# Peeling the first trip of the expert block pipeline's pair loops on the scalar, vector and tensor engines

A Trainium2 kernel in raw Bass, reviewed for correctness before it was run.

## The reference

~~~python
import numpy as np
import jax
import jax.numpy as jnp
def _softmax(x, axis=-1):
    return jax.nn.softmax(x, axis=axis)
def _gelu(x):
    return jax.nn.gelu(x, approximate=True)
def _silu(x):
    return jax.nn.silu(x)
def _sigmoid(x):
    return jax.nn.sigmoid(x)
def _layernorm(x, axis=-1, eps=1e-05):
    m = jnp.mean(x, axis=axis, keepdims=True)
    v = jnp.var(x, axis=axis, keepdims=True)
    return (x - m) / jnp.sqrt(v + eps)
def _scatter_add(tgt, idx, src, axis=0):
    return tgt.at[idx].add(src)
def _segment_sum(src, seg, n):
    return jax.ops.segment_sum(src, seg, n)
kernel_name = 'mk_hybrid_d1_jaxref_r8_8b538b'
def setup_inputs(seed: int=0):
    np.random.seed(seed)
    _w = jnp.asarray
    def _L0_attn_a_setup():
        import jax, jax.numpy as jnp
        import numpy as np
        B, T, C = (8, 256, 128)
        key = jax.random.key(seed)
        ks = jax.random.split(key, 5)
        x = jax.random.normal(ks[0], (B, T, C), dtype=jnp.float32)
        Wq = jax.random.normal(ks[1], (C, C), dtype=jnp.float32) * 0.01
        Wk = jax.random.normal(ks[2], (C, C), dtype=jnp.float32) * 0.01
        Wv = jax.random.normal(ks[3], (C, C), dtype=jnp.float32) * 0.01
        Wo = jax.random.normal(ks[4], (C, C), dtype=jnp.float32) * 0.01
        bo = jnp.zeros((C,), dtype=jnp.float32)
        return {'x': x, 'Wq': Wq, 'Wk': Wk, 'Wv': Wv, 'Wo': Wo, 'bo': bo}
    _L0_attn_a_in = _L0_attn_a_setup()
    def _L0_attn_b_setup():
        import jax, jax.numpy as jnp
        import numpy as np
        D_MODEL = 128
        N_HEADS = 16
        D_K = D_MODEL // N_HEADS
        key = jax.random.key(seed)
        ks = jax.random.split(key, 11)
        s = 1.0 / np.sqrt(D_MODEL)
        x = jax.random.normal(ks[0], (2, 256, D_MODEL), dtype=jnp.float32)
        Wq = jax.random.uniform(ks[1], (D_MODEL, D_MODEL), jnp.float32, -s, s)
        bq = jax.random.uniform(ks[2], (D_MODEL,), jnp.float32, -s, s)
        Wk = jax.random.uniform(ks[3], (D_MODEL, D_MODEL), jnp.float32, -s, s)
        bk = jax.random.uniform(ks[4], (D_MODEL,), jnp.float32, -s, s)
        Wv = jax.random.uniform(ks[5], (D_MODEL, D_MODEL), jnp.float32, -s, s)
        bv = jax.random.uniform(ks[6], (D_MODEL,), jnp.float32, -s, s)
        Wo = jax.random.uniform(ks[7], (D_MODEL, D_MODEL), jnp.float32, -s, s)
        bo = jax.random.uniform(ks[8], (D_MODEL,), jnp.float32, -s, s)
        gamma = jnp.ones((D_MODEL,), jnp.float32)
        beta = jnp.zeros((D_MODEL,), jnp.float32)
        return {'x': x, 'Wq': Wq, 'bq': bq, 'Wk': Wk, 'bk': bk, 'Wv': Wv, 'bv': bv, 'Wo': Wo, 'bo': bo, 'gamma': gamma, 'beta': beta}
    _L0_attn_b_in = _L0_attn_b_setup()
    def _L0_ffn_setup():
        import jax, jax.numpy as jnp
        import numpy as np
        B, S, DIM, FFN, E = (4, 256, 128, 512, 8)
        key = jax.random.key(seed)
        k0, k1, k2, k3 = jax.random.split(key, 4)
        scale = 0.02
        return {'hidden_states': jax.random.normal(k0, (B, S, DIM), jnp.float32), 'router_w': jax.random.normal(k1, (DIM, E), jnp.float32) * scale, 'router_b': jnp.zeros((E,), jnp.float32), 'w1': jax.random.normal(k2, (E, DIM, 2 * FFN), jnp.float32) * scale, 'w2': jax.random.normal(k3, (E, FFN, DIM), jnp.float32) * scale}
    _L0_ffn_in = _L0_ffn_setup()
    _d = {'L0_attn_a_x': _L0_attn_a_in['x'], 'L0_attn_a_Wq': _L0_attn_a_in['Wq'], 'L0_attn_a_Wk': _L0_attn_a_in['Wk'], 'L0_attn_a_Wv': _L0_attn_a_in['Wv'], 'L0_attn_a_Wo': _L0_attn_a_in['Wo'], 'L0_attn_a_bo': _L0_attn_a_in['bo'], 'L0_attn_b_Wq': _L0_attn_b_in['Wq'], 'L0_attn_b_bq': _L0_attn_b_in['bq'], 'L0_attn_b_Wk': _L0_attn_b_in['Wk'], 'L0_attn_b_bk': _L0_attn_b_in['bk'], 'L0_attn_b_Wv': _L0_attn_b_in['Wv'], 'L0_attn_b_bv': _L0_attn_b_in['bv'], 'L0_attn_b_Wo': _L0_attn_b_in['Wo'], 'L0_attn_b_bo': _L0_attn_b_in['bo'], 'L0_attn_b_gamma': _L0_attn_b_in['gamma'], 'L0_attn_b_beta': _L0_attn_b_in['beta'], 'L0_ffn_router_w': _L0_ffn_in['router_w'], 'L0_ffn_router_b': _L0_ffn_in['router_b'], 'L0_ffn_w1': _L0_ffn_in['w1'], 'L0_ffn_w2': _L0_ffn_in['w2']}
    _x0 = _d['L0_attn_a_x']
    _d['L0_attn_a_x'] = jax.random.normal(jax.random.fold_in(jax.random.key(seed), 1), (2, 1024, 128), dtype=_x0.dtype)
    del _x0
    return _d
def reference(L0_attn_a_x, L0_attn_a_Wq, L0_attn_a_Wk, L0_attn_a_Wv, L0_attn_a_Wo, L0_attn_a_bo, L0_attn_b_Wq, L0_attn_b_bq, L0_attn_b_Wk, L0_attn_b_bk, L0_attn_b_Wv, L0_attn_b_bv, L0_attn_b_Wo, L0_attn_b_bo, L0_attn_b_gamma, L0_attn_b_beta, L0_ffn_router_w, L0_ffn_router_b, L0_ffn_w1, L0_ffn_w2):
    def _L0_attn_a_ref(x, Wq, Wk, Wv, Wo, bo):
        import jax, jax.numpy as jnp
        import numpy as np
        B, T, C = (8, 256, 128)
        Bn, Tn, Cn = x.shape
        q = jnp.einsum('btc,dc->btd', x, Wq) * 0.1
        k = jnp.einsum('btc,dc->btd', x, Wk) * 0.1
        v = jnp.einsum('btc,dc->btd', x, Wv)
        att = jnp.einsum('bqd,bkd->bqk', q, k)
        rows = jnp.arange(Tn)
        mask = (rows[:, None] >= rows[None, :]).astype(x.dtype)
        att = att * mask - (1.0 - mask)
        att = att / (jnp.sum(att, axis=-1, keepdims=True) + 1e-05)
        y = jnp.einsum('bqk,bkd->bqd', att, v)
        y = jnp.einsum('btc,dc->btd', y, Wo) + bo
        return y
    def _L0_attn_b_ref(x, Wq, bq, Wk, bk, Wv, bv, Wo, bo, gamma, beta):
        import jax, jax.numpy as jnp
        import numpy as np
        D_MODEL = 128
        N_HEADS = 16
        D_K = D_MODEL // N_HEADS
        B, S, D = x.shape
        q = (x @ Wq + bq).reshape(B, S, N_HEADS, D_K).transpose(0, 2, 1, 3)
        k = (x @ Wk + bk).reshape(B, S, N_HEADS, D_K).transpose(0, 2, 1, 3)
        v = (x @ Wv + bv).reshape(B, S, N_HEADS, D_K).transpose(0, 2, 1, 3)
        scale = 1.0 / jnp.sqrt(jnp.float32(D_K))
        scores = jnp.einsum('bhqd,bhkd->bhqk', q, k) * scale
        attn = jax.nn.softmax(scores, axis=-1)
        context = jnp.einsum('bhqk,bhkd->bhqd', attn, v)
        context = context.transpose(0, 2, 1, 3).reshape(B, S, D)
        output = context @ Wo + bo
        y = x + output
        mu = jnp.mean(y, axis=-1, keepdims=True)
        var = jnp.mean(jnp.square(y - mu), axis=-1, keepdims=True)
        return (y - mu) * jax.lax.rsqrt(var + 1e-05) * gamma + beta
    def _L0_ffn_ref(hidden_states, router_w, router_b, w1, w2):
        import jax, jax.numpy as jnp
        import numpy as np
        B, S, DIM, FFN, E = (4, 256, 128, 512, 8)
        b, s, d = hidden_states.shape
        x = hidden_states.reshape(-1, d)
        logits = x @ router_w + router_b
        route = jax.nn.softmax(logits, axis=1)
        max_prob = jnp.max(route, axis=1, keepdims=True)
        max_ind = jnp.argmax(route, axis=1)
        out = jnp.zeros_like(x)
        num_experts = w1.shape[0]
        for e in range(num_experts):
            h = x @ w1[e]
            a, g = jnp.split(h, 2, axis=1)
            y = jax.nn.silu(a) * g @ w2[e]
            out = jnp.where((max_ind == e)[:, None], y, out)
        out = out * max_prob
        return out.reshape(b, s, d)
    x = L0_attn_a_x
    x = x + _L0_attn_a_ref(_layernorm(x, axis=-1), L0_attn_a_Wq, L0_attn_a_Wk, L0_attn_a_Wv, L0_attn_a_Wo, L0_attn_a_bo)
    x = x + _L0_ffn_ref(_layernorm(x, axis=-1), L0_ffn_router_w, L0_ffn_router_b, L0_ffn_w1, L0_ffn_w2)
    x = x + _L0_attn_b_ref(_layernorm(x, axis=-1), L0_attn_b_Wq, L0_attn_b_bq, L0_attn_b_Wk, L0_attn_b_bk, L0_attn_b_Wv, L0_attn_b_bv, L0_attn_b_Wo, L0_attn_b_bo, L0_attn_b_gamma, L0_attn_b_beta)
    x = x + _L0_ffn_ref(_layernorm(x, axis=-1), L0_ffn_router_w, L0_ffn_router_b, L0_ffn_w1, L0_ffn_w2)
    return x
_drawn_inputs = setup_inputs
def setup_inputs(seed=0):
    import zlib
    import numpy as np
    out = dict(_drawn_inputs(seed))
    spreads = {'L0_attn_a_bo': (0.0, 0.1),
     'L0_attn_b_gamma': (1.0, 0.2),
     'L0_attn_b_beta': (0.0, 0.1),
     'L0_ffn_router_b': (0.0, 0.8)}
    factors = {'L0_attn_a_Wq': 8.0,
     'L0_attn_a_Wk': 7.315,
     'L0_attn_a_Wv': 8.0,
     'L0_attn_a_Wo': 8.0,
     'L0_attn_b_Wq': 8.0,
     'L0_attn_b_bq': 8.0,
     'L0_attn_b_Wk': 8.0,
     'L0_attn_b_bk': 8.0,
     'L0_attn_b_Wv': 3.238,
     'L0_attn_b_bv': 3.436,
     'L0_ffn_router_w': 8.0,
     'L0_ffn_w1': 8.0,
     'L0_ffn_w2': 8.0}
    for name, (base, spread) in spreads.items():
        noise = np.random.default_rng([zlib.crc32(name.encode()), seed]).standard_normal(out[name].shape)
        drawn = base * np.exp(spread * noise) if base else spread * noise
        out[name] = jnp.asarray(drawn.astype(out[name].dtype))
    for name, factor in factors.items():
        out[name] = (out[name] * factor).astype(out[name].dtype)
    return out
~~~

## The kernel before

This version passed the check below.

Parts that the change does not touch are left out, as marked.

~~~python
from contextlib import ExitStack
import concourse.bass as bass
from concourse import mybir
F32 = mybir.dt.float32
BF16 = mybir.dt.bfloat16
I32 = mybir.dt.int32
ACT = mybir.ActivationFunctionType
ALU = mybir.AluOpType
AX_X = mybir.AxisListType.X
P = 128
BATCH, SEQ = 2, 1024
NT = BATCH * SEQ // P
CH = SEQ // P
LN_EPS = 1e-5
EXPERTS, FFN = 8, 512
FJ = FFN // P
BLOCKS = NT + EXPERTS - 1
HEADS, DK = 16, 8
HG = 4
QH = 512
PARTS = 3
PRODUCTS = [(0, 0), (0, 1), (1, 0), (0, 2), (1, 1), (2, 0)]
SHIFT_ROW = 4 * DK
ROWS = len(PRODUCTS) * DK + PARTS
PROW = [n * DK if n < 4 else n * DK + PARTS for n in range(len(PRODUCTS))]
SCALE = (1.0 / DK) ** 0.5
HGROUPS = HEADS // HG
UNITS = BATCH * SEQ // QH
KT = SEQ // P
QT = QH // P
def constants():
# ... lines 32 to 34 left out
    rows = [
        np.eye(P),
        (p[:, None] < p[None, :]),
        np.tile(EXPERTS - e, (P, 1)),
        np.tile(P * np.arange(NT), (P, 1)),
        np.tile((e[None, :] <= e[:, None]).reshape(1, -1), (P, 1)),
        np.tile(np.arange(BLOCKS), (P, 1)),
    ]
    return np.ascontiguousarray(np.concatenate(rows, axis=1).astype(np.float32))
CONST_COLS = 2 * P + EXPERTS + NT + EXPERTS * EXPERTS + BLOCKS
def hybrid_layer(nc, x, a_wq, a_wk, a_wv, a_wo, a_bo, b_wq, b_bq, b_wk, b_bk, b_wv, b_bv, b_wo, b_bo,
                 b_gamma, b_beta, router_w, router_b, w1, w2, consts, out):
    with ExitStack() as ctx:
        def sb(name, shape, dt=F32):
            return ctx.enter_context(nc.sbuf_tensor(name, shape, dt))
        scope = [ctx]
        used = []
        def sem(name):
            used.append(scope[-1].enter_context(nc.semaphore(name)))
            return used[-1]
        def own(stack):
            return lambda name, shape, dt=F32: stack.enter_context(nc.sbuf_tensor(name, shape, dt))
        def dram(name, shape, dt):
            return nc.dram_tensor(name, shape, dt, kind="Internal").ap()
        psum = ctx.enter_context(nc.psum_tensor("psum", [P, 8, 512], F32))
        banks = [psum[:, n, :] for n in range(8)]
        X = sb("X", [P, NT, P])
        H = sb("H", [P, NT, P])
# ... lines 63 to 101 left out
        def tile_of(t, i):
            return t[:, bass.ds(i, 1), :].rearrange("p a b -> p (a b)")
        def linker(eng, done):
            count = [0]
            def link(ins):
                count[0] += 1
                ins.then_inc(done, 1)
                eng.wait_ge(done, count[0])
            return link
        def norm_stats(dve, link, src, stats_done, var_ready, std_ready):
            with dve.Fori(0, NT // 4) as i:
                for k in range(4):
                    dve.bn_stats(stats[:, bass.ds(i * 4 + k, 1), :].rearrange("p a b -> p (a b)"),
# ... lines 115 to 134 left out
        def linear_attention(sb):
            VX = P + 1
# ... lines 137 to 161 left out
            fin, xb_ready = sem("a_fin"), sem("a_xb")
            with nc.Block() as block:
                @block.sync
                def _(sp):
# ... lines 166 to 182 left out
                def _(pool):
# ... lines 184 to 187 left out
                    pool.wait_ge(cast_done, 4)
                    with pool.Fori(0, CH) as i:
                        for b in range(BATCH):
                            n = i * 2 + b + 1
# ... lines 192 to 195 left out
                def _(dve):
# ... lines 197 to 206 left out
                    dve.wait_ge(ones_ready, 1)
                    with dve.Fori(0, CH) as i:
                        for b in range(BATCH):
                            t = i + b * CH
# ... lines 211 to 248 left out
                def _(act):
# ... lines 250 to 254 left out
                    norm_sqrt(act, var_ready, std_ready)
                    with act.Fori(0, CH) as i:
                        for b in range(BATCH):
                            act.wait_ge(t_done, i * 2 + b + 1)
# ... lines 259 to 263 left out
                def _(pe):
                    pe.wait_ge(const_in, 16)
                    pe.wait_ge(aw_in, 16 * 5)
                    pe.transpose(banks[0][:, 0:P], aw[:, 3, :], ident).then_inc(wT_done, 1)
                    pe.matmul(banks[1][:, 0:P], aw[:, 0, :], aw[:, 1, :], start=True, stop=True)
                    pe.wait_ge(wT_copied, 1)
                    pe.matmul(banks[1][:, P:2 * P], aw[:, 2, :], woT[:], start=True, stop=True
                              ).then_inc(wp_done, 1)
                    pe.wait_ge(wp_copied, 2)
                    pe.wait_ge(ones_ready, 1)
                    with pe.Fori(0, CH) as i:
                        for b in range(BATCH):
                            pe.wait_ge(hn_ready, i * 2 + b + 1)
                            pe.transpose(banks[4 * b][:, 0:P], hn[:, b, :], ident).then_inc(t_done, 1)
                        for b in range(BATCH):
                            n = i * 2 + b + 1
                            pe.wait_ge(hT_ready, n)
                            pe.wait_ge(state_ready, n)
                            pe.matmul(banks[4 * b + 1][:, 0:P], gmat[:], hT[:, b, :], start=True, stop=True
                                      ).then_inc(g_done, 1)
                            pe.matmul(banks[4 * b + 2][:, 0:P], hT[:, b, :], vmat[:], start=True, stop=True
                                      ).then_inc(v_done, 1)
                        for b in range(BATCH):
                            pe.wait_ge(gT_ready, i * 2 + b + 1)
                            pe.matmul(banks[4 * b][:, 0:P], hT[:, b, :], gT[:, b, :], start=True, stop=True
                                      ).then_inc(s_done, 1)
                        for b in range(BATCH):
                            pe.wait_ge(vx_ready, i * 2 + b + 1)
                            pe.matmul(banks[4 * b + 3][:, 0:VX], neg_ones[:], vx[:, b, :], start=True, stop=True)
                            pe.matmul(banks[4 * b + 3][:, VX:2 * VX], hn[:, b, :], vx[:, b, :],
                                      start=True, stop=True).then_inc(bd_done, 1)
                        for b in range(BATCH):
                            pe.matmul(banks[4 * b + 1][:, 0:VX], gT[:, b, :], state[:, b, :],
                                      start=True, stop=False)
                            pe.wait_ge(sTm_ready, i * 2 + b + 1)
                            pe.matmul(banks[4 * b + 1][:, 0:VX], sTm[:, b, :], vx[:, b, :],
                                      start=False, stop=True).then_inc(o_done, 1)
        slot_i = sb("slot_i", [P, NT], I32)
        prob = sb("prob", [P, NT])
        def experts(layer, own_sb):
            tag = f"f{layer}"
            first = layer == 0
            def sb(name, shape, dt=F32):
                return own_sb(f"{tag}_{name}", shape, dt)
# ... lines 308 to 333 left out
            zero_ready = sem(f"{tag}_zero")
            with nc.Block() as block:
                @block.vector
                def _(dve):
# ... lines 338 to 383 left out
                        act.activation(hT_g[:, g % 2, :], banks[g % 2][:], ACT.Copy).then_inc(t_copied, 1)
                    act.wait_ge(e_in, 1)
                    act.activation(rt_a[:], rt_a[:], ACT.Exp).then_inc(e_done, 1)
                @block.tensor
                def _(pe):
                    pe.wait_ge(bw_in, 16 * 12)
                    def logits(g):
                        pe.wait_ge(t_copied, g + 1)
                        for k in range(4):
                            t = 4 * g + k
                            last = pe.matmul(banks[2][:, t * EXPERTS:(t + 1) * EXPERTS],
                                             hT_g[:, g % 2, k * P:(k + 1) * P], rw_sb[:], start=True, stop=True)
                        if g == NT // 4 - 1:
                            last.then_inc(l_done, 1)
                    for g in range(NT // 4):
                        pe.wait_ge(h_ready, 4 * g + 4)
                        for k in range(4):
                            last = pe.transpose(banks[g % 2][:, k * P:(k + 1) * P], H[:, 4 * g + k, :], ident)
                        last.then_inc(t_done, 1)
                        if g:
                            logits(g - 1)
                    logits(NT // 4 - 1)
                    pe.wait_ge(oh_ready, 1)
                    ohf = onehot_bf[:].rearrange("p t e -> p (t e)")
                    pe.matmul(banks[4][:, 0:NT * EXPERTS], ones_bf[:], ohf, start=True, stop=True)
                    pe.matmul(banks[3][:, 0:NT * EXPERTS], before_bf[:], ohf, start=True, stop=False)
                    for t in range(NT - 1):
                        last = pe.matmul(banks[3][:, (t + 1) * EXPERTS:NT * EXPERTS], ones_bf[:],
                                         onehot_bf[:, t:t + 1, :].broadcast_to([P, NT - 1 - t, EXPERTS]),
                                         start=False, stop=(t == NT - 2))
                    last.then_inc(r_done, 1)
                @block.gpsimd
                def _(pool):
                    if first:
                        pool.memset(zero_pad[:], 0.0).then_inc(zero_ready, 1)
                        pool.wait_ge(zero_ready, 1)
                        for n in range(BLOCKS):
                            pool.dma_start(slots_dram[n * P:(n + 1) * P, :], zero_pad[:]).then_inc(pad_in, 16)
                        pool.wait_ge(pad_in, 16 * BLOCKS)
                    pool.wait_ge(slots_ready, 1)
                    pool.wait_ge(h_ready, NT)
                    for t in range(NT):
                        pool.indirect_dma_start(slots_dram, bass.IndirectOffsetOnAxis(slot_i[:, t:t + 1], 0),
                                                H[:, t, :], None).then_inc(scattered, 16)
                    pool.wait_ge(scattered, 16 * NT * (layer + 1))
            xin_ready = [sem(f"{tag}_xin{s}") for s in range(2)]
            y_out = [sem(f"{tag}_yout{s}") for s in range(2)]
            xt_done, xT_ready, up_done, up_ready, gated_ready, gt_done, gT_ready, y_done, y_ready = (
                sem(f"{tag}_{n}") for n in ("xt", "xT", "up", "upr", "gat", "gt", "gTr", "y", "yr"))
            PAIRS = (BLOCKS - 1) // 2
            with nc.Block() as block:
                @block.sync
                def _(sp):
                    for s in range(2):
                        sp.dma_start(xin[:, s, :], slots_dram[s * P:(s + 1) * P, :]).then_inc(xin_ready[s], 16)
                    def load(n, s):
                        sp.wait_ge(xt_done, n - 1)
                        sp.dma_start(xin[:, s, :], slots_dram[bass.ds(n * P, P), :]).then_inc(xin_ready[s], 16)
                    with sp.Fori(0, PAIRS - 1) as i:
                        for s in range(2):
                            load(i * 2 + 2 + s, s)
                    load(BLOCKS - 1, (BLOCKS - 1) % 2)
                @block.scalar
                def _(act):
                    def store(n, s):
                        act.wait_ge(y_ready, n + 1)
                        act.dma_start(ys_dram[bass.ds(n * P, P), :], yout[:, s, :]).then_inc(y_out[s], 16)
                    def silu(n, s):
                        act.wait_ge(up_done, n + 1)
                        act.activation(up[:, s, :], banks[2 * s][:], ACT.Silu).then_inc(up_ready, 1)
                    def turn(n, s):
                        act.wait_ge(gt_done, n + 1)
                        act.activation(gatedT[:, s, :], banks[4][:], ACT.Copy).then_inc(gT_ready, 1)
                    silu(0, 0)
                    with act.Fori(0, PAIRS) as i:
                        for k in range(2):
                            turn(i * 2 + k, k)
                            silu(i * 2 + k + 1, (k + 1) % 2)
                            store(i * 2 + k, k)
                    turn(BLOCKS - 1, 0)
                    store(BLOCKS - 1, 0)
                    act.wait_ge(y_out[0], 16 * (PAIRS + 1))
                    act.wait_ge(y_out[1], 16 * PAIRS)
                @block.vector
                def _(dve):
                    def enter(n, s):
                        dve.wait_ge(xt_done, n + 1)
                        dve.tensor_copy(xT[:, s, :], banks[5][:, 0:P]).then_inc(xT_ready, 1)
                    def gate(n, s):
                        dve.wait_ge(up_ready, n + 1)
                        dve.tensor_tensor(gated[:, s, :], banks[2 * s + 1][:], up[:, s, :], ALU.mult
                                          ).then_inc(gated_ready, 1)
                    def leave(n, s, uses):
                        dve.wait_ge(y_done, n + 1)
                        dve.wait_ge(y_out[s], 16 * uses)
                        dve.tensor_copy(yout[:, s, :], banks[6][:, 0:P]).then_inc(y_ready, 1)
                    enter(0, 0)
                    with dve.Fori(0, PAIRS) as i:
                        for k in range(2):
                            enter(i * 2 + k + 1, (k + 1) % 2)
                            gate(i * 2 + k, k)
                            leave(i * 2 + k, k, i)
                    gate(BLOCKS - 1, 0)
                    leave(BLOCKS - 1, 0, PAIRS)
                @block.tensor
                def _(pe):
                    pe.wait_ge(w1_in, 16)
                    pe.wait_ge(w2_in, 16)
                    def expert_of(n):
                        return pe.value_load(owner[0:1, bass.ds(n, 1)], min_val=0, max_val=EXPERTS - 1)
                    def enter(n, s, use):
                        pe.wait_ge(xin_ready[s], 16 * use)
                        pe.transpose(banks[5][:, 0:P], xin[:, s, :], ident).then_inc(xt_done, 1)
                    def turn(n, s):
                        pe.wait_ge(gated_ready, n + 1)
                        for j in range(FJ):
                            last = pe.transpose(banks[4][:, j * P:(j + 1) * P], gated[:, s, j * P:(j + 1) * P],
                                                ident)
                        last.then_inc(gt_done, 1)
                    def up_product(n, s):
                        e = expert_of(n)
                        pe.wait_ge(xT_ready, n + 1)
                        for half in range(2):
                            last = pe.matmul(banks[2 * s + half][:], xT[:, s, :],
                                             w1_sb[:, bass.ds(e, 1), half * FFN:(half + 1) * FFN]
                                             .rearrange("p a n -> p (a n)"), start=True, stop=True)
                        last.then_inc(up_done, 1)
                    def down_product(n, s):
                        e = expert_of(n)
                        pe.wait_ge(gT_ready, n + 1)
                        pe.wait_ge(y_ready, n)
                        for j in range(FJ):
                            last = pe.matmul(banks[6][:, 0:P], gatedT[:, s, j * P:(j + 1) * P],
                                             w2_sb[:, bass.ds(e, 1), j, :].rearrange("p a n -> p (a n)"),
                                             start=(j == 0), stop=(j == FJ - 1))
                        last.then_inc(y_done, 1)
                    enter(0, 0, 1)
                    up_product(0, 0)
                    with pe.Fori(0, PAIRS) as i:
                        for k in range(2):
                            n = i * 2 + k
                            enter(n + 1, (k + 1) % 2, i + 1 + k)
                            turn(n, k)
                            up_product(n + 1, (k + 1) % 2)
                            down_product(n, k)
                    turn(BLOCKS - 1, 0)
                    down_product(BLOCKS - 1, 0)
            with nc.Block() as block:
                @block.gpsimd
                def _(pool):
                    for t in range(NT):
                        pool.indirect_dma_start(work[:, t, :], None, ys_dram,
                                                bass.IndirectOffsetOnAxis(slot_i[:, t:t + 1], 0)
                                                ).then_inc(gathered[t // 4], 16)
                @block.vector
                def _(dve):
                    for g in range(4):
                        dve.wait_ge(gathered[g], 16 * 4 * (layer + 1))
                        for t in range(4 * g, 4 * g + 4):
                            dve.scalar_tensor_tensor(X[:, t, :], work[:, t, :], prob[:, t:t + 1], X[:, t, :],
                                                     ALU.mult, ALU.add).then_inc(x_done, 1)
            return None
        def softmax_attention(stack):
            sb = own(stack)
            ctxb = sb("ctxb", [P, NT, P])
            vall = sb("vall", [P, BATCH, KT, P])
            hT_g = sb("b_hT", [P, 2, 4 * P])
            def project(sb):
                full = sb("full", [P, 2, 2, QH])
                rest = sb("rest", [P, 2, 2, QH])
                parts = sb("parts", [P, 2, 2, PARTS, QH], BF16)
                zero_one = sb("zero_one", [P, 2, SEQ], BF16)
                link_d, stats_done, var_ready, std_ready, h_ready = (
                    sem(f"b_{n}") for n in ("link", "stats", "var", "std", "h"))
                t_done, t_copied, qk_done, v_done, head_ready, rest_ready, mid_ready, low_ready, v_ready = (
                    sem(f"b_{n}") for n in ("t", "tc", "qk", "v", "hd", "rs", "md", "lw", "vr"))
                rows_ready, rows_out = sem("b_rows"), sem("b_rows_out")
                parts_out = [[sem(f"b_out{o}{s}") for s in range(2)] for o in range(2)]
                NG = NT // 4
                with nc.Block() as block:
                    @block.gpsimd
                    def _(pool):
                        pool.memset(zero_one[:, 0, :], 0.0).then_inc(rows_ready, 1)
                        pool.memset(zero_one[:, 1, :], 1.0).then_inc(rows_ready, 1)
                    @block.vector
                    def _(dve):
                        link = linker(dve, link_d)
                        norm_stats(dve, link, X, stats_done, var_ready, std_ready)
                        for t in range(NT):
                            normed(dve, H[:, t, :], X[:, t, :], t).then_inc(h_ready, 1)
                        def split(n):
                            g, o = n // 2, n % 2
                            dve.wait_ge(head_ready, n + 1)
                            dve.tensor_tensor(rest[:, o, g % 2, :], full[:, o, g % 2, :],
                                              parts[:, o, g % 2, 0, :], ALU.subtract).then_inc(rest_ready, 1)
# ... lines 579 to 596 left out
                    def _(act):
# ... lines 598 to 617 left out
                        for n in range(2 * NG):
                            if n % 2 and n // 2 + 1 < NG:
                                turned(n // 2 + 1)
                            head(n)
# ... lines 622 to 625 left out
                    def _(pe):
# ... lines 627 to 632 left out
                        for g in range(NG):
# ... lines 634 to 637 left out
                            for o in range(2):
                                if g >= 2:
                                    pe.wait_ge(head_ready, 2 * (g - 2) + o + 1)
                                pe.matmul(banks[base + o], bw_sb[:, o, :], hT_g[:, g % 2, :], start=True, stop=True
                                          ).then_inc(qk_done, 1)
                            if g >= 2:
                                pe.wait_ge(v_ready, g - 1)
                            for k in range(4):
                                last = pe.matmul(banks[base + 2][:, k * P:(k + 1) * P],
                                                 hT_g[:, g % 2, k * P:(k + 1) * P], bw_sb[:, 2, :],
                                                 start=True, stop=True)
                            last.then_inc(v_done, 1)
                    @block.sync
# ... lines 651 to 666 left out
            def attend(sb):
# ... lines 668 to 693 left out
                TOP = 8 * UNITS
                def rounds(eng, body):
                    body(0, True, False)
                    with eng.Fori(1, HGROUPS - 1) as i:
                        body(i, False, False)
                    body(HGROUPS - 1, False, True)
                with nc.Block() as block:
                    @block.sync
                    def _(sp):
# ... lines 703 to 713 left out
                        def load_shift(u, s):
                            sp.wait_ge(rows_ready, u + 1)
                            for j in range(HG):
                                row = 64 * (j % 2) + SHIFT_ROW
                                sp.dma_start(qst[row:row + PARTS, s, j // 2, :],
                                             shift_rows[j * PARTS:(j + 1) * PARTS, s % 2, :]
                                             ).then_inc(shift_in[s], 16)
                        def body(i, first, last):
                            for s in range(UNITS):
                                u = i * UNITS + s
                                if not (last and s == UNITS - 1):
                                    load_shift(u + 1, (s + 1) % UNITS)
                                if not last:
                                    sp.wait_ge(score_done[1], u * KT + KT)
                                    load_q(i + 1, s)
# ... lines 729 to 736 left out
                        load_shift(0, 0)
                        rounds(sp, body)
                    @block.gpsimd
                    def _(pool):
# ... lines 741 to 747 left out
                        for b in range(BATCH):
                            stage(0, b)
                        with pool.Fori(1, HGROUPS) as i:
                            for b in range(BATCH):
                                pool.wait_ge(pv_done[3], (i - 1) * 2 * UNITS + 4 * b + 4)
# ... lines 753 to 755 left out
                    def _(dve):
# ... lines 757 to 761 left out
                        def make_shift(u):
                            dve.wait_ge(max_read[0], u * 16 + 16)
                            dve.wait_ge(max_read[1], u * 16 + 16)
                            dve.tensor_reduce(shift[:], mx[:].rearrange("p q k h -> p q h k"), AX_X, ALU.max,
                                              negate=True).then_inc(shift_link, 1)
                            dve.wait_ge(shift_link, u * 4 + 1)
                            dve.tensor_copy(shift_parts[:, :, :, 0], shift[:]).then_inc(shift_link, 1)
# ... lines 769 to 776 left out
                        def normalise(i, s):
# ... lines 778 to 782 left out
                            dve.tensor_tensor(ctxb[:, QT * s:QT * (s + 1), bass.ds(i * HG * DK, HG * DK)]
# ... lines 784 to 786 left out
                                              ).then_inc(ctx_ready, 1)
                        def body(i, first, last):
                            for s in range(UNITS):
                                u = i * UNITS + s
                                for kt in range(KT):
                                    if kt < 4 and not (last and s == UNITS - 1):
                                        maxima(u + 1, s + 1, 16 + 4 * kt, 20 + 4 * kt)
                                    if kt == 2 and not (first and s == 0):
                                        normalise(i if s else i - 1, (s - 1) % UNITS)
                                    if kt == 3 and not (last and s == UNITS - 1):
                                        make_shift(u + 1)
                                    if kt >= 4 and not (last and s >= UNITS - 2):
                                        maxima(u + 2, s + 2, 4 * kt - 16, 4 * kt - 12)
                        maxima(0, 0, 0, 32)
                        make_shift(0)
                        maxima(1, 1, 0, 16)
                        rounds(dve, body)
                        normalise(HGROUPS - 1, UNITS - 1)
                    @block.scalar
                    def _(act):
# ... lines 807 to 809 left out
                        def copy_rows(u, s):
                            act.wait_ge(rows_done, u + 1)
                            act.activation(shift_rows[:, s % 2, :], banks[7][0:HG * PARTS, :].bitcast(BF16)[:, 0:QH],
                                           ACT.Copy).then_inc(rows_ready, 1)
                        def body(i, first, last):
                            for s in range(UNITS):
                                u = i * UNITS + s
                                for kt in range(KT):
                                    for pair in range(2):
                                        act.wait_ge(score_done[pair], u * KT + kt + 1)
                                        if pair == 0 and not (first and s == 0 and kt < 4):
                                            act.wait_ge(pv_done[kt % 4], u * 2 + kt // 4)
                                        act.activation(probs[:, kt % 4, 2 * pair:2 * pair + 2, :],
                                                       psum[:, 2 * pair:2 * pair + 2, :], ACT.Exp, scale=SCALE
                                                       ).then_inc(exp_done[pair], 1)
                                    if kt == 0 and not (first and s == 0):
                                        copy_ctx(u - 1)
                                    if kt == 5 and not (last and s == UNITS - 1):
                                        copy_rows(u + 1, s + 1)
                        copy_rows(0, 0)
                        rounds(act, body)
                        copy_ctx(HGROUPS * UNITS - 1)
                    @block.tensor
                    def _(pe):
                        def scores_for_max(i, s, u, n0, n1):
# ... lines 835 to 838 left out
                            for n in range(n0, n1):
                                qt, kh, j = n // 8, n // 4 % 2, n % 4
                                base = 64 * (j % 2)
                                if not (isinstance(u, int) and u == 0 and n < 2):
                                    pe.wait_ge(max_read[n % 2], u * 16 + n // 2)
                                pe.matmul(banks[4 + n % 2], qst[base:base + ROWS, s, j // 2, qt * P:(qt + 1) * P],
                                          kst[base:base + ROWS, b, j // 2, kh * 512:(kh + 1) * 512],
                                          start=True, stop=True).then_inc(max_scores[n % 2], 1)
                        def shift_to_rows(u):
                            pe.wait_ge(parts_ready, u + 1)
# ... lines 849 to 852 left out
                            last.then_inc(rows_done, 1)
                        def scores(u, s, kt, first):
                            for pair in range(2):
                                if not (first and s == 0 and kt == 0):
                                    pe.wait_ge(exp_done[pair], u * KT + kt)
                                for r in range(2):
                                    last = pe.matmul(banks[2 * pair + r],
                                                     kst[64 * r:64 * r + ROWS, s // 2, pair, kt * P:(kt + 1) * P],
                                                     qst[64 * r:64 * r + ROWS, s, pair, :], start=True, stop=True)
                                last.then_inc(score_done[pair], 1)
                        def weigh_values(i, u, s, kt):
                            pe.wait_ge(exp_done[0], u * KT + kt + 1)
                            pe.wait_ge(exp_done[1], u * KT + kt + 1)
                            if kt == 0:
                                pe.wait_ge(v_staged[s // 2], i + 1)
                                if not (isinstance(u, int) and u == 0):
                                    pe.wait_ge(ctxT_ready, u)
                            for j in range(HG):
# ... lines 871 to 873 left out
                        def turn_ctx(u):
# ... lines 875 to 878 left out
                            last.then_inc(ctx_turned, 1)
                        def body(i, first, last):
                            for s in range(UNITS):
                                u = i * UNITS + s
                                before_it = not (first and s == 0)
                                for kt in range(KT):
                                    if kt == 0:
                                        pe.wait_ge(shift_in[s], (i + 1) * 16 * HG)
                                    scores(u, s, kt, first)
                                    if kt < 4 and not (last and s == UNITS - 1):
                                        scores_for_max(i + (s + 1) // UNITS, (s + 1) % UNITS, u + 1,
                                                       16 + 4 * kt, 20 + 4 * kt)
                                    if kt >= 4 and not (last and s >= UNITS - 2):
                                        scores_for_max(i + (s + 2) // UNITS, (s + 2) % UNITS, u + 2,
                                                       4 * kt - 16, 4 * kt - 12)
                                    if kt:
                                        weigh_values(i, u, s, kt - 1)
                                    elif before_it:
                                        weigh_values(i if s else i - 1, u - 1, (s - 1) % UNITS, KT - 1)
                                    if kt == 2 and before_it:
                                        turn_ctx(u - 1)
                                    if kt == 5 and not (last and s == UNITS - 1):
                                        if before_it:
                                            pe.wait_ge(ctx_ready, u)
# ... lines 903 to 906 left out
                        shift_to_rows(0)
                        rounds(pe, body)
                        weigh_values(HGROUPS - 1, HGROUPS * UNITS - 1, UNITS - 1, KT - 1)
                        pe.wait_ge(ctx_ready, HGROUPS * UNITS - 1)
                        turn_ctx(HGROUPS * UNITS - 1)
            def output():
                link_d, stats_done, var_ready, std_ready = (sem(f"o_{n}") for n in ("link", "stats", "var", "std"))
                t_done, t_copied, p_done, y_ready, n_ready = (sem(f"o_{n}") for n in ("t", "tc", "p", "y", "n"))
                NG = NT // 4
                with nc.Block() as block:
                    @block.vector
                    def _(dve):
                        link = linker(dve, link_d)
                        for g in range(NG):
                            dve.wait_ge(p_done, g + 1)
                            dve.tensor_tensor(work[:, 4 * g:4 * g + 4, :],
                                              banks[2 + g % 2].rearrange("p (t c) -> p t c", t=4),
                                              H[:, 4 * g:4 * g + 4, :], ALU.add).then_inc(y_ready, 1)
                        dve.wait_ge(y_ready, NG)
                        norm_stats(dve, link, work, stats_done, var_ready, std_ready)
                        for t in range(NT):
# ... lines 928 to 939 left out
                    def _(pe):
# ... lines 941 to 945 left out
                        for g in range(NG):
# ... lines 947 to 949 left out
                            if g >= 2:
                                pe.wait_ge(y_ready, g - 1)
                            for k in range(4):
                                last = pe.matmul(banks[2 + g % 2][:, k * P:(k + 1) * P],
                                                 hT_g[:, g % 2, k * P:(k + 1) * P], bw_sb[:, 3, :],
                                                 start=True, stop=True)
                            last.then_inc(p_done, 1)
            with ExitStack() as inner:
                project(own(inner))
            with ExitStack() as inner:
                attend(own(inner))
            output()
        x_done = sem("x_done")
        used.clear()
        with ExitStack() as semaphores:
            scope.append(semaphores)
            with ExitStack() as stack:
                linear_attention(own(stack))
            with ExitStack() as stack:
                experts(0, own(stack))
            with nc.Block() as block:
                @block.sync
                def _(sp):
                    for s in used:
                        sp.sem_clear(s)
            scope.pop()
        with ExitStack() as stack:
            softmax_attention(stack)
        with ExitStack() as stack:
            experts(1, own(stack))
        final = sem("final")
        with nc.Block() as block:
            @block.sync
            def _(sp):
                sp.dma_start(out.rearrange("b (t p) c -> p (b t) c", p=P), X[:]).then_inc(final, 16)
                sp.wait_ge(final, 16)
_INS = ["L0_attn_a_x", "L0_attn_a_Wq", "L0_attn_a_Wk", "L0_attn_a_Wv", "L0_attn_a_Wo", "L0_attn_a_bo",
# ... lines 987 to 989 left out
def kernel(**inputs):
    import numpy as np
    import concourse.bacc as bacc
    from concourse.bass_utils import run_bass_kernel_spmd
    nc = bacc.Bacc("TRN2", target_bir_lowering=False, num_devices=1)
    arrays = {name: np.ascontiguousarray(inputs[name]) for name in _INS}
    arrays["shape_tables"] = constants()
    args = [nc.dram_tensor(name, a.shape, mybir.dt.from_np(a.dtype), kind="ExternalInput").ap()
            for name, a in arrays.items()]
    out = nc.dram_tensor("out", inputs["L0_attn_a_x"].shape, F32, kind="ExternalOutput").ap()
# ... lines 1000 to 1003 left out
~~~

## The change

The expert feed-forward stage walks 23 token blocks in pairs, one dynamic loop per engine. The change adds a `pairs` helper that emits the first pair as straight-line code with a constant index and loops over the remaining pairs. In the peeled trip, the waits for a store or an output copy that has no predecessor (`y_out[s]` at 0, and `y_ready` at 0 for block 0) are omitted. All other waits, buffers and PSUM banks keep their roles.

~~~diff
--- before.py
+++ after.py
@@ -430,8 +430,12 @@
             y_out = [sem(f"{tag}_yout{s}") for s in range(2)]
             xt_done, xT_ready, up_done, up_ready, gated_ready, gt_done, gT_ready, y_done, y_ready = (
                 sem(f"{tag}_{n}") for n in ("xt", "xT", "up", "upr", "gat", "gt", "gTr", "y", "yr"))
             PAIRS = (BLOCKS - 1) // 2
+            def pairs(eng, body):
+                body(0, True)
+                with eng.Fori(1, PAIRS) as i:
+                    body(i, False)
             with nc.Block() as block:
                 @block.sync
                 def _(sp):
                     for s in range(2):
@@ -454,13 +458,14 @@
                     def turn(n, s):
                         act.wait_ge(gt_done, n + 1)
                         act.activation(gatedT[:, s, :], banks[4][:], ACT.Copy).then_inc(gT_ready, 1)
                     silu(0, 0)
-                    with act.Fori(0, PAIRS) as i:
+                    def body(i, first):
                         for k in range(2):
                             turn(i * 2 + k, k)
                             silu(i * 2 + k + 1, (k + 1) % 2)
                             store(i * 2 + k, k)
+                    pairs(act, body)
                     turn(BLOCKS - 1, 0)
                     store(BLOCKS - 1, 0)
                     act.wait_ge(y_out[0], 16 * (PAIRS + 1))
                     act.wait_ge(y_out[1], 16 * PAIRS)
@@ -472,18 +477,20 @@
                     def gate(n, s):
                         dve.wait_ge(up_ready, n + 1)
                         dve.tensor_tensor(gated[:, s, :], banks[2 * s + 1][:], up[:, s, :], ALU.mult
                                           ).then_inc(gated_ready, 1)
-                    def leave(n, s, uses):
+                    def leave(n, s, stored, first=False):
                         dve.wait_ge(y_done, n + 1)
-                        dve.wait_ge(y_out[s], 16 * uses)
+                        if not first:
+                            dve.wait_ge(y_out[s], 16 * stored)
                         dve.tensor_copy(yout[:, s, :], banks[6][:, 0:P]).then_inc(y_ready, 1)
                     enter(0, 0)
-                    with dve.Fori(0, PAIRS) as i:
+                    def body(i, first):
                         for k in range(2):
                             enter(i * 2 + k + 1, (k + 1) % 2)
                             gate(i * 2 + k, k)
-                            leave(i * 2 + k, k, i)
+                            leave(i * 2 + k, k, i, first)
+                    pairs(dve, body)
                     gate(BLOCKS - 1, 0)
                     leave(BLOCKS - 1, 0, PAIRS)
                 @block.tensor
                 def _(pe):
@@ -507,26 +514,28 @@
                             last = pe.matmul(banks[2 * s + half][:], xT[:, s, :],
                                              w1_sb[:, bass.ds(e, 1), half * FFN:(half + 1) * FFN]
                                              .rearrange("p a n -> p (a n)"), start=True, stop=True)
                         last.then_inc(up_done, 1)
-                    def down_product(n, s):
+                    def down_product(n, s, first=False):
                         e = expert_of(n)
                         pe.wait_ge(gT_ready, n + 1)
-                        pe.wait_ge(y_ready, n)
+                        if not first:
+                            pe.wait_ge(y_ready, n)
                         for j in range(FJ):
                             last = pe.matmul(banks[6][:, 0:P], gatedT[:, s, j * P:(j + 1) * P],
                                              w2_sb[:, bass.ds(e, 1), j, :].rearrange("p a n -> p (a n)"),
                                              start=(j == 0), stop=(j == FJ - 1))
                         last.then_inc(y_done, 1)
                     enter(0, 0, 1)
                     up_product(0, 0)
-                    with pe.Fori(0, PAIRS) as i:
+                    def body(i, first):
                         for k in range(2):
                             n = i * 2 + k
                             enter(n + 1, (k + 1) % 2, i + 1 + k)
                             turn(n, k)
                             up_product(n + 1, (k + 1) % 2)
-                            down_product(n, k)
+                            down_product(n, k, first and k == 0)
+                    pairs(pe, body)
                     turn(BLOCKS - 1, 0)
                     down_product(BLOCKS - 1, 0)
             with nc.Block() as block:
                 @block.gpsimd
~~~

## The check

The check is the build for the chip, then a run in the instruction-level simulator with its race detector on. The run must end, and the outputs must be finite and agree with the reference within bounds. The ways it can end:

A. it passes
B. a data race: two accesses to the same memory (SBUF, PSUM or DRAM) that nothing orders, a PSUM bank conflict among them
C. a semaphore race: a wait that different increments can meet, or an increment or clear that is not ordered with a wait and can change what the wait sees
D. deadlock or hang: instructions wait on each other for ever, whether the build finds the cycle, the simulator stops, or the run times out
E. NaN or inf turns up in an output or on the way
F. wrong values: finite, but they differ from the reference by more than the check allows
G. a read of memory that was never written or still holds another tile's data, or an access out of bounds
H. the build refuses the kernel: no space, an operand or instruction that the hardware rules do not allow, or a check of the builder such as low-precision accumulation
I. the chip stops the program with an error

## The review, before the run

Sizes: NT = 16, BLOCKS = 23, PAIRS = 11. `body(0, True)` covers n = 0 and 1. `Fori(1, PAIRS)` covers i = 1..10, so n = 2..21. The tail handles block 22. No block is skipped or repeated on any of the three engines. The sync engine keeps its own loop, loading blocks 2..21 and then 22.

**Removed waits, the riskiest part.**
- `leave(..., first)` drops `y_out[s] >= 16*0` for n = 0 (slot 0) and n = 1 (slot 1). Both are the first write of their `yout` slot, so no store is in flight. From i = 1, `16 * stored` with `stored = i` counts the i earlier stores of slot k. At n = 2 it asks for 16, which is the store of block 0. The tail asks `y_out[0]` for 16*11, and blocks 0, 2, ..., 20 are 11 stores.
- `down_product(n, k, first and k == 0)` drops the `y_ready` wait for n = 0 only. Block 1 still waits `y_ready >= 1` before it overwrites `banks[6]`. Dropping the wait for k = 1 as well would have been a race on bank 6, but the code does not.
- A wait for 0 on a counter starting at 0 orders nothing. Earlier users of bank 6 and of the `yout` bytes sit in earlier `nc.Block()`s, exactly as before.

**Counts in the peeled trip.**
- PE runs `enter(1,1,1)` and `enter(2,0,2)`, so `xin_ready[1] >= 16` and `xin_ready[0] >= 32`. The second needs `load(2,0)`, which waits `xt_done >= 1`, given by `enter(0,0,1)`. No cycle.
- ACT runs turn 0, silu 1, store 0, turn 1, silu 2, store 1, the old trip order. DVE runs enter 1, gate 0, leave 0, enter 2, gate 1, leave 1. Both match PE's order: enter 1, turn 0, up 1, down 0, enter 2, turn 1, up 2, down 1.
- Deadlock: silu(1) needs up 1, which needs xT 1, which DVE gives before gate 0. PE's turn 0 needs gate 0, which needs silu 0, issued before the loop. Everything proceeds.

**Buffer reuse, unchanged.**
- `banks[5]`: `enter(n+1)` follows `up_product(n)`, which waited `xT_ready >= n+1`.
- `banks[4]`: `turn(n+1)` follows `down_product(n)`, which waited `gT_ready >= n+1`.
- `banks[0..3]`: `up_product(n+1)` follows `turn(n)`. That waited `gated_ready >= n+1`, hence `gate(n)`; since DVE runs in order, `gate(n-1)`, the last reader of the target pair, is done too.
- `gated` and `up` slots: rewritten only after `up_done` for the new block, which PE issues after its earlier turn on that slot.
- `xin`: `load` waits `xt_done >= n-1`, untouched.

**Names and scope.** `experts` has its own `first = layer == 0`, read by the pool code. The new `first` is a parameter of `body`, `leave` and `down_product`, so it shadows locally and rebinds nothing. Each `body` is local to its engine function. Defaults of `False` keep the tail calls correct.

**Build.** Constant indices already pass through `bass.ds`, `value_load` and the waits: `up_product(0, 0)`, `store(BLOCKS - 1, 0)` and `down_product(BLOCKS - 1, 0)` did so. `Fori` with a start of 1 is used in `attend`. PE has four more `value_load`s per layer, ten instead of six. They are short-lived, and the old loop body already held four in straight line.

**Numerics, layout, uninitialised reads.** The same operands, start and stop flags, and offsets are used. With i = 0 every address equals the old first trip's.

**Semaphores.** Increment totals per layer are unchanged, so the closing waits `16 * (PAIRS + 1)` and `16 * PAIRS` and the `sem_clear` block still fit.

The place that deserves the least trust is PE's extra straight-line `value_load`s, for register pressure. After that come the omitted waits, which the counts close.

A 94%, B 1.5%, C 1%, D 1%, E 0.2%, F 0.5%, G 0.3%, H 1.3%, I 0.2%

Forecast: A

## The result

The version passed the check.

## Why

The version passed the build, the simulator run with its race detector, and the comparison. The version before passed the same check. The two differ only in the peeled pair and in the waits dropped inside it.

**Which blocks run.** `body(0, True)` covers blocks 0 and 1. `Fori(1, PAIRS)` with PAIRS = 11 covers blocks 2 to 21, and the tail covers block 22. The scalar, vector and tensor engines all call the same `pairs`, so their counts stay in step with the sync engine's unchanged loop. A loop still starting at 0 would have run blocks 0 and 1 twice and shifted every count (not run).

**The output slots.** `dve.wait_ge(y_out[s], 16 * stored)` protects `yout[:, s, :]` from being rewritten while a store DMA still reads it. In the peeled trip blocks 0 and 1 are the first users of slots 0 and 1, so the old wait asked for 0. For block 2, `stored` is `i` = 1 and the wait asks for 16, which is block 0's store. Block 3 asks the same of slot 1. The tail asks slot 0 for 176: blocks 0, 2, ..., 20 make 11 stores. Nothing else the vector engine waits for covers the store's completion. Passing a number one lower would therefore have let block 2 overwrite bytes still in flight (not run).

**PSUM bank 6.** `down_product` writes it and `leave` copies it out. The dropped wait, `pe.wait_ge(y_ready, n)` at n = 0, asked for 0. The expression `first and k == 0` keeps the wait for block 1. A second path gives the same order if the vector engine finishes its instructions in the order of issue. `down_product(1)` waits for `gT_ready` 2, which needs `turn(1)` on both engines, which needs `gated_ready` 2. The vector engine issues `gate(1)` after `leave(0)`. Whether the race detector would accept that path alone is not settled.

**Input slots.** `enter(n + 1, (k + 1) % 2, i + 1 + k)` asks for one load in slot 1 and two in slot 0 when i = 0. At i = 10 it asks for 11 loads in slot 1 (blocks 1, 3, ..., 21) and 12 in slot 0 (blocks 0, 2, ..., 22). The helper hands on the true `i`; an index counted from zero again inside the loop would have made these waits too low (not run).

**Banks 0 to 3.** `up_product(n + 1)` follows `turn(n)`, which waited for `gated_ready` n + 1. All gates up to n have then read their banks, and each of them waited for its `silu`.

**Names.** `first` in `body`, `leave` and `down_product` is a parameter. The outer `first = layer == 0`, which the pool code reads, is not rebound.

**Not settled.** Both versions passed, so no run shows that omitting the waits for 0 matters. The gain or cost of the extra straight-line code is not shown either.

## On a chip

The pass does not show speed. The PSUM page of the Trainium skill says that two engines on one bank and quadrant at once raise an error on the chip; here the semaphores in the code keep the writer and the reader of bank 6 apart, but no chip run is shown.

## The review in hindsight

The forecast was right. What decided it was taking each dropped wait separately: all of them asked for 0, block 1 keeps its wait on `y_ready`, and block 2 asks `y_out[0]` for 16, the store of block 0.

One step claims too much: "Dropping the wait for k = 1 as well would have been a race on bank 6, but the code does not." That treated `y_ready` as the only thing between `leave(0)` and `down_product(1)`. The vector engine's body has `leave` of block 0 before `gate` of block 1, and `down_product(1)` depends on that gate through `gated_ready`, `gt_done` and `gT_ready`. Elsewhere the review itself relies on the vector engine running in order. The claim needed that chain worked out, or a remark that it was open.

The list of reused buffers also leaves out `xT` and `gatedT`. Both are safe. Each is rewritten only after a later transpose on the tensor engine, issued after the product that read the slot's previous contents.

## What to carry to other kernels

When a loop's first trip is peeled, write down the first value that each wait asks for in the peeled trip, in the first looped trip and in the tail, and count the increments behind it. A wait that asked for 0 orders nothing, so leaving it out changes no order; check what else orders the first use of the buffer. Before calling any other wait essential or redundant, follow the other semaphore chains between the same two accesses. For a buffer that a DMA reads, look for the wait on the DMA's own completion count: the Trainium skill's page on DMA says that only the full increment means the transfer has landed.
